# Interest-evolution recommender: GRU over history, attention softmax, attention-gated GRU, prediction MLP

A Trainium2 kernel in Tile, and a series of changes to it. Each change is traced through the code, then its result is given.

The batch of 1024 is split into two halves of 512 columns. `gru_phase` runs 100 GRU steps per half, with gates on TensorE into PSUM, sigmoid and tanh on ScalarE and updates on VectorE; hidden states are transposed into `kt` tiles, stored to the DRAM tensors `keys_d`, and weighted by a staged softmax into `pooled`. A value read at run time then selects one of three traced copies of `augru_phase`, which differ in the column widths per step. That phase gathers keys and attention weights from DRAM by index, runs the attention-gated GRU over single-slot PSUM pools, and finishes samples with `predict`. The framework derives every semaphore from the reads and writes of the tiles, DRAM tiles included, and a tile keeps its slot until its last traced access.

## The inputs

The reference program's inputs, by name, type and shape:

~~~text
r_user_embedding: float32 [1024, 128]
r_item_historical_embedding: float32 [1024, 100, 128]
r_item_embedding: float32 [1024, 128]
r_mask: int32 [1024, 100]
r_sequential_length: int32 [1024]
L0_rec_gru_Wih: float32 [384, 128]
L0_rec_gru_Whh: float32 [384, 128]
L0_rec_gru_bih: float32 [384]
L0_rec_gru_bhh: float32 [384]
L0_rec_att_W0: float32 [80, 512]
L0_rec_att_b0: float32 [80]
L0_rec_att_W1: float32 [40, 80]
L0_rec_att_b1: float32 [40]
L0_rec_att_W2: float32 [1, 40]
L0_rec_att_b2: float32 [1]
L0_rec_aug_Wr: float32 [128, 256]
L0_rec_aug_br: float32 [128]
L0_rec_aug_Wu: float32 [128, 256]
L0_rec_aug_bu: float32 [128]
L0_rec_aug_Wh: float32 [128, 256]
L0_rec_aug_bh: float32 [128]
L0_rec_ph_W0: float32 [200, 640]
L0_rec_ph_b0: float32 [200]
L0_rec_ph_W1: float32 [80, 200]
L0_rec_ph_b1: float32 [80]
L0_rec_ph_W2: float32 [1, 80]
L0_rec_ph_b2: float32 [1]
~~~

## The kernel

This version passes the check below. Parts that the changes do not touch are left out, as marked.

~~~python
from contextlib import ExitStack
import concourse.bass as bass
import concourse.tile as tile
from concourse import mybir
from concourse.bass import ts
from concourse.masks import make_identity
from concourse._compat import with_exitstack
F32 = mybir.dt.float32
BF16 = mybir.dt.bfloat16
I32 = mybir.dt.int32
U8 = mybir.dt.uint8
AF = mybir.ActivationFunctionType
ALU = mybir.AluOpType
AX = mybir.AxisListType
PSUM = bass.MemoryType.PSUM
DRAM = bass.MemoryType.DRAM
P = 128
B = 1024
T = 100
HB = 512
NH = B // HB
NG = B // P
GH = HB // P
R = 32
KH = HB // R
NK = B // R
A0, A1 = 80, 40
M0, M1 = 200, 80
MC = 100
QA, QB = (2, 3), (3, 2)
# ... lines 31 to 34 left out
SC = tuple(R * b + A1 - R for b in QB)
# ... lines 36 to 39 left out
ENDS = (*range(8, 81, 8), 86, 90, 93, 96, 98, T)
G = 4
WHOLE = 1
READ = [G] * WHOLE + [2 * G] * ((T - WHOLE * G) // (2 * G))
READ += [T - sum(READ)] * (sum(READ) < T)
FIRST = [sum(READ[:q]) for q in range(len(READ))]
AHEAD = 2
GATHER = 70
EIGHTH, LEAST = 8, 96
LINES = (((0, 2, 38), (16, 8, 41)), ((0, 40, 41),))
ROOM = [
# ... lines 51 to 53 left out
ALIVE = [[min(HB, 2 * -(-r // (2 * EIGHTH))) for r in room] for room in ROOM] + [[HB] * T]
WIDTHS = [[max(LEAST, n) for n in alive] for alive in ALIVE]
FREE_BANK, EARLY_BANKS, LATE_BANKS = 6, (2, 5, 6, 0), (3, 4, 1)
PR = P // NH
BQ = B // (P // R)
HALF_TIME = T // 2
@with_exitstack
def kernel_body(ctx: ExitStack, tc: tile.TileContext, a: dict, out: bass.AP):
    nc = tc.nc
    const = ctx.enter_context(tc.tile_pool(name="const", bufs=1))
    dram = ctx.enter_context(tc.tile_pool(name="dram", bufs=1, space=DRAM))
    keys_d = [
        dram.tile([B, n * P] if q < WHOLE else [NK * P, n * R], F32, name=f"keys_d{q}")
        for q, n in enumerate(READ)
    ]
    mask_d = dram.tile([T, B], BF16, name="mask_d")
    inv_d = dram.tile([B, 2], I32, name="inv_d")
    over_d = dram.tile([1, 1], I32, name="over_d")
    att_d = [dram.tile([T, HB], F32, name=f"att_d{i}") for i in range(NH)]
    pooled_d = [
        dram.tile([B, n], F32, name=f"pooled_d{j}") for j, n in enumerate((R, P - R))
    ]
    rlen_d = dram.tile([NG, P], F32, name="rlen_d")
    part_d = dram.tile([B, M0], F32, name="part_d")
    early_d = dram.tile([B, 1], F32, name="early_d")
    def load(name, shape, src=None, dt=F32):
        t = const.tile(shape, dt, name=name)
        nc.sync.dma_start(out=t, in_=a[name] if src is None else src)
        return t
    ident = const.tile([P, P], F32, name="ident")
    item = const.tile([P, B], F32, name="item")
    hist = const.tile([P, B], F32, name="hist")
    pooled = const.tile([P, NK, R], F32, name="pooled")
    idx = const.tile([P, GH, NH * 2], I32, name="idx")
    idx_k = const.tile([P, KH, NH], I32, name="idx_k")
    idx_p = const.tile([P, HB // PR], I32, name="idx_p")
    h3 = [const.tile([P, HB], F32, name=f"h3_{i}") for i in range(NH)]
    mid = ctx.enter_context(tc.tile_pool(name="mid", bufs=2))
    kx = ctx.enter_context(tc.tile_pool(name="kx", bufs=NH))
    later = {}
    def gather(dst, src, g, i):
        nc.gpsimd.indirect_dma_start(
            out=dst,
            out_offset=None,
            in_=src,
            in_offset=bass.IndirectOffsetOnAxis(ap=idx[:, g, 2 * i : 2 * i + 1], axis=0),
        )
    rows = {}
    def load_rows(q, i, width, tiles):
        n = READ[q]
        if q < WHOLE:
            r = rows[q, i] = tiles.tile([P, GH, n * P], F32, tag="once", name="rows")
            for g in range(GH):
                gather(r[:, g, :], keys_d[q], g, i)
                yield
            return
        parts, tag = (2, "kt") if tiles is kx else (1, "rows")
        some = [
            tiles.tile([P, KH // parts, n * R], F32, tag=tag, name="rows") for _ in range(parts)
        ]
        rows[q, i] = some
        for k in range(-(-width // R)):
            load_row(q, i, k)
            yield
    def load_row(q, i, k):
        some = rows[q, i]
        part, at = divmod(k, KH // len(some))
        r = some[part]
        if later.get("pace") is not None:
            nc.gpsimd.tensor_copy(r[:, at, 0:1], later["pace"])
        nc.gpsimd.indirect_dma_start(
            out=r[:, at, :],
            out_offset=None,
            in_=keys_d[q],
            in_offset=bass.IndirectOffsetOnAxis(ap=idx_k[:, k, i : i + 1], axis=0),
        )
    def all_of(steps):
        for _ in steps:
            pass
    def gru_phase(pools):
        wih = const.tile([P, 3, P], F32, name="wih")
        nc.sync.dma_start(out=wih, in_=a["wih"])
        xp = pools.enter_context(tc.tile_pool(name="xp", bufs=8))
        x_first = xp.tile([P, HB], F32, name="x")
# ... lines 138 to 140 left out
        x_second = xp.tile([P, HB], F32, name="x")
# ... lines 142 to 144 left out
        pre = pools.enter_context(tc.tile_pool(name="pre", bufs=1))
        brz = const.tile([P, 2], F32, name="brz")
        nc.gpsimd.memset(hist, 0.0)
        table = pre.tile([P, 1], F32, name="table")
        nc.scalar.activation(table, hist[:, 0:1], AF.Sigmoid)
        wk, wkq, wq, w12, bm = [], [], [], [], []
        for i in range(NH):
            for l, n in ((wk, "wk"), (wkq, "wkq"), (wq, "wq"), (w12, "w12_")):
                l.append(const.tile([P, P], F32, name=f"{n}{i}"))
                nc.gpsimd.memset(l[i], 0.0)
            bm.append(const.tile([P, 1], F32, name=f"bm{i}"))
            nc.gpsimd.memset(bm[i], 0.0)
        s_bs = []
        for j in range(2 * NH):
            s_bs.append(const.tile([P, HB], F32, name=f"s_b{j}"))
            nc.gpsimd.memset(s_bs[j], 0.0)
        q0 = pre.tile([P, B], F32, name="q0")
        hp = pools.enter_context(tc.tile_pool(name="hp", bufs=5))
        wp = pools.enter_context(tc.tile_pool(name="wp", bufs=2))
        sp = pools.enter_context(tc.tile_pool(name="sp", bufs=2))
        kp = pools.enter_context(tc.tile_pool(name="kp", bufs=3 * NH))
        ps = pools.enter_context(tc.tile_pool(name="ps", bufs=6, space=PSUM))
        pa = pools.enter_context(tc.tile_pool(name="pa", bufs=2, space=PSUM))
        idle = wp.tile([P, HB], F32, tag="kq", name="idle", bufs=2 * NH)
        nc.vector.memset(idle, 0.0)
        for _ in range(2):
            p = pa.tile([P, HB], F32, tag="a", name="pd")
# ... lines 172 to 191 left out
        def item_part():
            for i in range(NH):
                pq = ps.tile([P, HB], F32, tag="g", name="pq")
                nc.tensor.matmul(
                    pq, lhsT=wq[i], rhs=item[:, ts(i, HB)], start=True, stop=True
                )
                nc.scalar.activation(q0[:, ts(i, HB)], pq, AF.Identity, bias=bm[i])
        def load_later():
            once = dict(tag="once")
            mask_ti = mid.tile([T, B], I32, name="mask_ti", **once)
# ... lines 202 to 206 left out
            mask_tb = mid.tile([T, B], BF16, name="mask_tb", **once)
# ... lines 208 to 210 left out
            on = pre.tile([P, NK, T], U8, name="on")
            later["on"] = on
            for i in reversed(range(NH)):
                mask_i = mid.tile([P, KH, T], I32, name="mask_i", **once)
# ... lines 215 to 223 left out
            len_i = pre.tile([P, NG], I32, name="len_i")
            nc.sync.dma_start(out=len_i, in_=a["len_i"].rearrange("(g p) -> p g", p=P))
            step_i = pre.tile([P, T], I32, name="step_i")
            nc.gpsimd.iota(step_i, pattern=[[1, T]], base=0, channel_multiplier=0)
            ids = pre.tile([P, NG, 2], I32, name="ids")
            nc.gpsimd.iota(ids[:, :, 0], pattern=[[P, NG]], base=0, channel_multiplier=1)
            rooms = []
            for j, lines in enumerate(LINES):
                rooms.append(pre.tile([1, T], I32, name=f"room_i{j}"))
# ... lines 233 to 241 left out
            length = pre.tile([P, NG], F32, name="length")
            nc.scalar.copy(length, len_i)
            step = pre.tile([P, T], F32, name="step")
            nc.scalar.copy(step, step_i)
            own = pre.tile([P, NG], F32, name="own")
            nc.scalar.copy(own, ids[:, :, 0])
            room = []
            for j, room_i in enumerate(rooms):
                room.append(pre.tile([1, T], F32, name=f"room{j}"))
                nc.scalar.copy(room[-1], room_i)
            yield
            alive = mid.tile([P, NG, T], F32, name="alive", **once)
# ... lines 254 to 259 left out
            ones = pre.tile([P, 1], F32, name="ones")
            nc.gpsimd.memset(ones, 1.0)
            rlen = pre.tile([P, NG], F32, name="rlen")
            nc.vector.reciprocal(rlen, length)
            nc.sync.dma_start(out=rlen_d.rearrange("g p -> p g"), in_=rlen)
            len_r = mid.tile([P, B], I32, name="len_r", **once)
            nc.sync.dma_start(out=len_r, in_=a["len_i"].partition_broadcast(P))
            yield
            count = ps.tile([1, T], F32, tag="g", name="count")
# ... lines 269 to 272 left out
            over = pre.tile([1, len(LINES)], F32, name="over")
# ... lines 274 to 284 left out
            over_i = pre.tile([1, 1], I32, name="over_i")
# ... lines 286 to 288 left out
            order = mid.tile([P, B], F32, name="order", **once)
            nc.scalar.copy(order, len_r)
            yield
            row = mid.tile([P, B], F32, name="row", **once)
# ... lines 293 to 304 left out
            r3 = pre.tile([P, 1], F32, name="r3")
            quarter = pre.tile([P, 1], F32, name="quarter")
# ... lines 307 to 315 left out
            place = pre.tile([P, NG], F32, name="place")
# ... lines 317 to 324 left out
            rank = pre.tile([P, NG], F32, name="rank")
            rank_i = pre.tile([P, NG], I32, name="rank_i")
            for g in range(NG):
                above = mid.tile([P, B], F32, name="above", **once)
# ... lines 329 to 356 left out
            place_i = pre.tile([P, KH, NH, 2], I32, name="place_i")
            len_k = pre.tile([P, NK], I32, name="len_k")
# ... lines 359 to 369 left out
            last = pre.tile([P, NK], F32, name="last")
            nc.scalar.copy(last, len_k)
            column = pre.tile([P, R], F32, name="column")
            nc.vector.tensor_scalar(column, step[:, :R], quarter, None, ALU.add)
            yield
            used = pre.tile([P, NK, R], U8, name="used")
# ... lines 376 to 400 left out
        class Half:
# ... lines 402 to 413 left out
            def load(self, t, again=False):
                if t or again:
                    x = xp.tile([P, HB], F32, name="x")
                    nc.sync.dma_start(out=x, in_=a["hist_x"][t][:, self.cols])
                    self.x[t] = x
            def load_mask(self, t):
                m = xp.tile([P, HB], BF16, name="m")
                nc.sync.dma_start(
                    out=m, in_=mask_d[t, self.cols].partition_broadcast(P)
                )
                self.m[t] = m
            def history(self, t):
                acc = hist[:, self.cols]
                x, m = self.x[t], self.m.pop(t)
                d = wp.tile([P, HB], F32, tag="kw", name="xm")
                nc.gpsimd.tensor_mul(d, x, m)
                nc.gpsimd.tensor_add(acc, acc, d)
            def gru(self, t, after_gate, after_sum):
                x = self.x[t]
                h = self.h[t - 1] if t else hist[:, self.cols]
                hn = hp.tile([P, HB], F32, tag="h", name="hn")
                self.h[t] = hn
                def gate(g, parts):
                    p = ps.tile([P, HB], F32, tag="g", name=f"ps{g}")
                    for j, (w, v) in enumerate(parts):
                        for q in range(P // R):
                            nc.tensor.matmul(
# ... lines 441 to 445 left out
                            )
                    return p
                both = ((wih, x), (whh, h)) if t else ((wih, x),)
                pr = gate(0, both)
                r = wp.tile([P, HB], F32, tag="r", name="r")
                nc.scalar.activation(r, pr, AF.Sigmoid, bias=brz[:, 0:1])
                after_gate()
                if t:
                    ph = gate(2, ((whh, h),))
                pi = gate(2, ((wih, x),))
                pz = gate(1, both)
                u = wp.tile([P, HB], F32, tag="u", name="u")
# ... lines 458 to 466 left out
                else:
                    nc.vector.tensor_scalar_mul(u, r, bhh[:, 2:3])
                nc.vector.tensor_add(pi, pi, u)
                nc.scalar.activation(pi, pi, AF.Tanh, bias=bih[:, 2:3])
                nc.scalar.activation(pz, pz, AF.Sigmoid, bias=brz[:, 1:2])
                after_sum()
                d = wp.tile([P, HB], F32, tag="d", name="d")
                nc.vector.tensor_sub(d, h, pi)
                nc.vector.tensor_mul(d, pz, d)
                nc.vector.tensor_add(pi, pi, d)
                self.copy = hn, pi
                if t == T - 1 and self.i:
                    self.keep()
                kq = wp.tile([P, HB], F32, tag="kq", name="kq", bufs=2 * NH)
                nc.vector.tensor_mul(kq, pi, item[:, self.cols])
                self.first[t] = hn, kq
            def keep(self):
                if self.copy is not None:
                    nc.scalar.copy(*self.copy)
                    self.copy = None
            def transpose(self, t):
                q, n = divmod(t, G)
                h = self.h.pop(t) if t < T - 1 else self.h[t]
                if n == 0:
                    self.kt[q] = (kx if q % 4 == 1 else kp).tile(
                        [P, KH, G, R], F32, tag="kt", name="kt"
                    )
                kt = self.kt[q]
                nc.vector.transpose(kt[:, :, n, :], h.rearrange("p (k r) -> p k r", r=R))
                if q < WHOLE:
                    to = keys_d[q][self.cols, :].rearrange(
                        "(k r) (n a c) -> n a r k c", r=R, n=G, c=R
                    )
                    for p in range(P // R):
                        nc.sync.dma_start(
                            out=to[n, p], in_=kt[p * R : (p + 1) * R, :, n, :]
                        )
                elif n == G - 1 and t < T - 1:
                    self.store(q)
            def store(self, q):
                row, part = divmod(q - WHOLE, 2)
                nc.sync.dma_start(
                    out=keys_d[WHOLE + row].rearrange("(k p) m -> p k m", p=P)[
                        :, self.ks, ts(part, G * R)
                    ],
                    in_=self.kt[q].rearrange("p k n c -> p k (n c)"),
                )
            def pool(self, count, eng):
                while count and self.todo:
                    e, n, t = self.todo.pop(0)
                    count -= t is not None
                    acc = pooled[:, self.ks, :]
                    psum = eng is nc.vector and e[1] is not None
                    w = e[psum][:, self.ks, n].unsqueeze(2).to_broadcast(acc.shape)
                    if t is None:
                        eng.tensor_mul(acc, acc, w)
                        continue
                    k = self.kt[t // G][:, :, t % G, :]
                    if t == 0:
                        eng.tensor_mul(acc, k, w)
                    else:
                        if psum:
                            d = blocked(banks["kw"])
                        else:
                            d = wp.tile([P, KH, R], F32, tag="kw", name="kw")
                        eng.tensor_mul(d, k, w)
                        eng.tensor_add(acc, acc, d)
                    if t is not None and t % G == G - 1:
                        del self.kt[t // G]
            def load_features(self):
                self.rlen = xp.tile([P, HB], F32, tag="x", name="rlen")
                nc.sync.dma_start(
                    out=self.rlen,
                    in_=rlen_d.rearrange("g p -> (g p)")[self.cols].partition_broadcast(P),
                )
                self.user = xp.tile([P, HB], F32, tag="x", name="user")
                nc.sync.dma_start(out=self.user, in_=a["user"][:, self.cols])
            def cross_features(self):
                acc = hist[:, self.cols]
                nc.gpsimd.tensor_mul(acc, acc, self.rlen)
                self.cross = xp.tile([P, HB], F32, tag="x", name="cross")
                nc.gpsimd.tensor_mul(self.cross, item[:, self.cols], acc)
            def features(self, g):
                if g == 0:
                    self.part = kp.tile([P, GH, M0], F32, tag="kt", name="part")
                b = slice(self.i * HB + g * P, self.i * HB + (g + 1) * P)
                comb = (
                    self.user[:, ts(g, P)], item[:, b], hist[:, b], self.cross[:, ts(g, P)]
                )
                p = banks["f"][g % 2][:, :M0]
                for c, v in enumerate(comb):
                    nc.tensor.matmul(
                        p,
                        lhsT=v,
                        rhs=later["m0"][:, c, :],
                        start=(c == 0),
                        stop=(c == len(comb) - 1),
                    )
                yield
                nc.scalar.copy(self.part[:, g, :], p)
                if g == GH - 1:
                    nc.sync.dma_start(
                        out=part_d[self.cols, :].rearrange("(g p) f -> p g f", p=P),
                        in_=self.part,
                    )
                yield
        def blocked(t):
            return t.rearrange("p (k r) -> p k r", r=R)
# ... lines 575 to 577 left out
        def attend(t):
            p = left[t] = [pa.tile([P, HB], F32, tag="a", name="pm") for _ in halves]
            old = [half.mv if t else hist[:, half.cols] for half in halves]
            k_rows = slice(0 if t <= T else 2 * R, P)
            def pack(i, q, w, v, start, stop):
                s = ts(q, R)
                nc.tensor.matmul(p[i][s, :], lhsT=w[:, s], rhs=v, start=start, stop=stop)
            def first(i, q, j):
                if t < T:
                    w = (wk, wkq)[j][i]
                    pack(i, q, w, halves[i].first[t][j], j == 0 and q != QB[i], j == 1)
            def more(i, q):
                pack(i, q, w12[i][k_rows, :], old[i][k_rows, :], True, q == QA[i] or t >= T)
            for turn in range(2 * NH):
                i, j = divmod(turn, 2)
                for q in range(2):
                    first(i, q, j)
                if i == 0:
                    for q in range(2, P // R):
                        more((QA, QB)[j].index(q), q)
                else:
                    for q in range(2, P // R):
                        first(QB.index(q), q, j)
        blocks = [0, *ENDS]
        soft = {"stages": [], "exp": None, "j": 0}
        def take(t):
            if t < 0:
                return
            p = left.pop(t)
            rows = slice(0 if t < T else 2 * R, P)
            sums = []
            for half in halves:
                if t < T:
                    sums.append(wp.tile([P, HB], F32, name="f"))
                    nc.vector.tensor_add(sums[-1], p[half.i], q0[:, half.cols])
            for half in halves:
                half.mv = wp.tile([P, HB], F32, name="mv", bufs=4)
                to, of, bias = half.mv[rows, :], p[half.i][rows, :], bm[half.i][rows, :]
                if t < T:
                    nc.scalar.activation(to, sums[half.i], AF.Relu)
                else:
                    nc.scalar.activation(to, of, AF.Relu, bias=bias)
            s, j = t - 2, soft["j"]
            if s < 0:
                return
            for half in halves:
                nc.sync.dma_start(
                    out=s_bs[NH * (j % 2) + half.i].rearrange("(p r) f -> p r f", r=R)[
                        :, s - blocks[j], :
                    ],
                    in_=half.mv[SC[half.i] : SC[half.i] + 1, :]
                    .unsqueeze(1)
                    .to_broadcast([1, P // R, HB]),
                )
            if s == blocks[j + 1] - 1:
                softmax()
        def softmax():
# ... lines 635 to 640 left out
            e = sp.tile([P, NK, 2 * G + 1], F32, name="e", bufs=3)
# ... lines 642 to 647 left out
            top = sp.tile([P, NK], F32, name="top", bufs=3)
            den = sp.tile([P, NK], F32, name="den", bufs=3)
# ... lines 650 to 652 left out
            def scores(i):
                ks = ts(i, KH)
                if banks:
                    pt = blocked(banks["pt"])
                else:
                    pt = pa.tile([P, KH, R], F32, tag="a", name="pt")
                nc.vector.transpose(
                    pt, s_bs[NH * (j % 2) + i].rearrange("p (k r) -> p k r", r=R)
                )
                nc.vector.tensor_mul(e[:, ks, :n], pt[:, :, :n], on[:, ks, :])
# ... lines 663 to 674 left out
            def exponents():
                nc.scalar.activation(e[:, :, :rows], e[:, :, :rows], AF.Exp)
            def sums():
                nc.vector.tensor_mul(e[:, :, :n], e[:, :, :n], on)
                nc.vector.tensor_reduce(den_n, e[:, :, :n], AX.X, ALU.add)
                if j:
                    old = sp.tile([P, NK], F32, name="old")
# ... lines 682 to 697 left out
        def stage(count=1):
            for _ in range(count):
                if soft["stages"]:
                    soft["stages"].pop(0)()
        def exponents():
            if soft["exp"] is not None:
                soft["exp"]()
                soft["exp"] = None
        def nothing():
            pass
# ... lines 708 to 710 left out
        def gather_early(n):
            for _ in range(n):
                next(more_early)
        late, again, early_from = 6, 24, 84
        for s in range(T):
# ... lines 716 to 719 left out
            def loads():
                for half in halves:
# ... lines 722 to 726 left out
                    if s == T - AHEAD:
                        half.load_features()
                if more_history and due == 0:
                    halves[i].load(n, again=True)
                    halves[i].load_mask(n)
            def after_gate():
                halves[1].keep()
                if s:
                    take(s - 2)
                loads()
            staged = None
            for half in halves:
                half.gru(
                    s,
                    after_gate if half.i == 0 else halves[0].keep,
                    (lambda: half.transpose(s - 1)) if s else nothing,
                )
                if half.i == 0:
                    staged = bool(soft["stages"])
                    stage(0 if last else 1)
            exponents()
            if s == 0:
                attention_weights()
            else:
                if not staged:
                    next(rest, None)
                if s == 1:
                    item_part()
                attend(s - 1)
            for n_x in range(s + (s > early_from), min(s + (s >= early_from), T - 1) + 1):
                for half in halves:
                    if n_x >= late:
                        half.history(n_x)
            for half in halves:
                if last:
                    half.cross_features()
            if s == T - 2:
                gather_early(4)
            for half in halves:
                half.pool(2 if len(half.todo) > 7 or s >= 92 else 1, nc.gpsimd)
                if s >= GATHER:
                    next(early[half.i], None)
            if more_history and due == 2:
                halves[i].history(n)
        all_of(rest)
        b = [ps.tile([P, HB], F32, tag="g", name="last") for _ in range(6)]
        banks.update(e=[b[0], b[5]], kw=b[4], pt=b[3], f=[b[1], b[2]])
        features = [half.features(g) for half in halves for g in range(GH)]
        def some(*these):
            for f in these:
                next(features[f])
        gather_early(4)
        some(0, 1)
        take(T - 2)
        attend(T - 1)
        stage(2)
        weights = soft["e"][0]
        exponents()
        some(0, 1)
        some(2, 3)
        take(T - 1)
        some(2, 3)
        attend(T)
        some(4)
        for half in halves:
            half.transpose(T - 1)
        stage()
        n = ENDS[-3] - ENDS[-4] + 1
        copy = banks["e"][0][:, : NK * n].rearrange("p (k n) -> p k n", n=n)
        nc.vector.tensor_copy(copy, weights[:, :, :n])
        for half in halves:
            half.todo = [
                ((w[0], copy if w[0] is weights else None), n, t) for w, n, t in half.todo
            ]
        halves[0].pool(T, nc.gpsimd)
        halves[1].pool(1, nc.vector)
        stage()
        take(T)
        some(4)
        attend(T + 1)
        some(5, 6)
        stage()
        take(T + 1)
        exponents()
        some(5, 6)
        some(7)
        for half in halves:
            half.store((T - 1) // G)
        halves[1].pool(T, nc.vector)
        stage()
        gather_early(3)
        halves[0].pool(T, nc.gpsimd)
        some(7)
        stage(2)
        exponents()
        stage()
        halves[0].pool(T, nc.gpsimd)
        halves[1].pool(T, nc.vector)
        gather_early(3)
        for half in reversed(halves):
            t = blocked(s_bs[NH * (soft["j"] % 2) + half.i])
            nc.vector.tensor_mul(t, later["used"][:, half.ks, :], pooled[:, half.ks, :])
            first, others = (
                d[half.cols, :].rearrange("(k r) (p c) -> p r k c", r=R, c=R) for d in pooled_d
            )
            nc.sync.dma_start(out=first[0], in_=t[:R])
            later["att", half.i] = [
                (others[p - 1], t[p * R : (p + 1) * R]) for p in range(1, P // R)
            ]
        for to, t in later["att", 1]:
            nc.sync.dma_start(out=to, in_=t)
    def augru_phase(pools, widths, alive):
        qp = pools.enter_context(tc.tile_pool(name="qp3", bufs=4 * NH))
        fp = pools.enter_context(tc.tile_pool(name="fp3", bufs=NH))
        wp = pools.enter_context(tc.tile_pool(name="wp3", bufs=3))
        sp = pools.enter_context(tc.tile_pool(name="sp3", bufs=2))
        kp = pools.enter_context(tc.tile_pool(name="kp3", bufs=4))
        ps = [
            pools.enter_context(tc.tile_pool(name=f"ps3_{n}", bufs=1, space=PSUM))
            for n in range(7)
        ]
        pa = pools.enter_context(tc.tile_pool(name="pa3", bufs=1, space=PSUM))
        wr, wu, wh = later["wr"], later["wu"], later["wh"]
        keys, att, opened, resets, states = {}, {}, {}, {}, {}
        later["pace"] = None
        ring = [*LATE_BANKS, *EARLY_BANKS]
        def bank(name, n=None):
            if n is None:
                n = ring.pop(0)
                ring.append(n)
            return ps[n].tile([P, HB], F32, tag="g", name=name)
        def first_step(i):
            k = keys.pop((0, i))
            gates = []
            for j, (n, f) in enumerate((("u", AF.Sigmoid), ("h", AF.Tanh))):
                if j:
                    p = pa.tile([P, HB], F32, tag="a", name=f"p{n}")
                else:
                    p = bank(f"p{n}", FREE_BANK)
                nc.tensor.matmul(p, lhsT=later["w" + n][:, 1, :], rhs=k, start=True, stop=True)
                gate = fp.tile([P, HB], F32, name=f"first_{n}")
                nc.scalar.activation(gate, p, f, bias=later["b" + n])
                gates.append(gate)
            return gates
        def gather_weights(i):
            r = wp.tile([P, GH, P], F32, tag="att_r", name="att_r", bufs=2)
            for g in range(GH):
                gather(r[:, g, :R], pooled_d[0], g, i)
            return r
        def gather_more():
            for i in range(NH):
                for g in range(GH):
                    r = sorted_rows[i][:, g, R:]
                    nc.gpsimd.tensor_copy(r[:, 0:1], later["pace"])
                    gather(r, pooled_d[1], g, i)
                    yield
        def weight_row(t, i, p):
            for g in range(GH):
                nc.tensor.matmul(
                    p[:, ts(g, P)],
                    lhsT=sorted_rows[i][:, g, t : t + 1].to_broadcast([P, P]),
                    rhs=ident,
                    start=True,
                    stop=True,
                )
        def first_state(i, p):
            weight_row(0, i, p)
            u, h = gates[i]
            nc.vector.tensor_mul(p, p, u)
            nc.vector.tensor_mul(h3[i], p, h)
        def first_weights(i, p):
            weight_row(1, i, p)
            at = att[1, i] = wp.tile([P, HB], F32, name="at", bufs=6)
            nc.scalar.copy(at, p)
        def store_weights(i, p, t0=0, t1=R):
            n = t1 - t0
            for g in range(GH):
                nc.tensor.transpose(p[:n, ts(g, P)], sorted_rows[i][:, g, t0:t1], ident)
            rows_t = wp.tile([P, HB], F32, tag="att_t", name="att_t", bufs=2)
            nc.vector.tensor_copy(rows_t[:n, :], p[:n, :])
            nc.sync.dma_start(out=att_d[i][t0:t1], in_=rows_t[:n, :])
            if t0 == 0:
                load_att(2, i)
        def load_att(t, i):
            w = widths[t]
            at = wp.tile([P, HB], F32, name="at", bufs=6)
            nc.sync.dma_start(
                out=at[:, :w], in_=att_d[i][t, :w].partition_broadcast(P)
            )
            att[t, i] = at
        def load_key(t, i, n=None):
            q = max(j for j, first in enumerate(FIRST) if first <= t)
            w, m, r = widths[t], t - FIRST[q], rows[q, i]
            k = qp.tile([P, HB], F32, name="k3")
            if q < WHOLE:
                p = pa.tile([P, HB], F32, tag="a", name="pk3") if n is None else bank("pk3", n)
                for g in range(-(-w // P)):
                    nc.tensor.transpose(p[:, ts(g, P)], r[:, g, ts(m, P)], ident)
                nc.scalar.copy(k[:, :w], p[:, :w])
            else:
                w, n = -(-w // R), KH // len(r)
                for j, part in enumerate(r):
                    u = min(w - j * n, n)
                    if u > 0:
                        nc.vector.transpose(
                            k.rearrange("p (k r) -> p k r", r=R)[:, j * n : j * n + u, :],
                            part[:, :u, ts(m, R)],
                        )
            keys[t, i] = k
        def open_gates(t, i, banks=(None,) * 3):
            k = keys.pop((t, i))[:, : widths[t]]
            for m, name, n in zip((wr, wh, wu), ("pr", "ph", "pu"), banks):
                p = opened[t, i, name] = bank(name, n)[:, : widths[t]]
                nc.tensor.matmul(p, lhsT=m[:, 1, :], rhs=k, start=True, stop=False)
        def close_gate(t, i, name, m, v):
            p = opened.pop((t, i, name))
            nc.tensor.matmul(p, lhsT=m[:, 0, :], rhs=v, start=False, stop=True)
            return p
        def open_state(t, i):
            r, u, rest = resets.pop((t, i))
            ph = close_gate(t, i, "ph", wh, r)
            c = wp.tile([P, HB], F32, name="c3")[:, : widths[t]]
            nc.scalar.activation(c, ph, AF.Tanh, bias=later["bh"])
            states[i] = u, c, rest, h3[i][:, : widths[t]]
        def half_step(t, i):
            w, h = widths[t], h3[i][:, : widths[t]]
            before, after = ((t - 1, 1), (t, 1)) if i == 0 else ((t, 0), (t + 1, 0))
            if before in resets:
                open_state(*before)
            pr = close_gate(t, i, "pr", wr, h)
            pu = close_gate(t, i, "pu", wu, h)
            nc.scalar.activation(pr, pr, AF.Sigmoid, bias=later["br"])
            nc.scalar.activation(pu, pu, AF.Sigmoid, bias=later["bu"])
            state = states.pop(1 - i, None)
            if state is not None:
                nc.vector.tensor_mul(state[0], state[0], state[1])
            r = wp.tile([P, HB], F32, name="r3")[:, :w]
            nc.vector.tensor_mul(r, h, pr)
            if state is not None:
                nc.vector.tensor_sub(state[3], state[0], state[2])
            if t == 1 and i == 0:
                store_weights(0, pa.tile([P, HB], F32, tag="a", name="pw"))
                first_state(1, spare)
            elif t == 1:
                first_weights(1, spare)
            nc.vector.tensor_mul(pu, pu, att.pop((t, i))[:, :w])
            rest = wp.tile([P, HB], F32, name="rest")[:, :w]
            nc.vector.scalar_tensor_tensor(
                out=rest, in0=pu, scalar=1.0, in1=h, op0=ALU.subtract, op1=ALU.mult
            )
            later["pace"] = rest[:, 0:1]
            resets[t, i] = r, pu, rest
            if after[0] < T and (*after, "pr") not in opened:
                open_gates(*after)
            if t == 1 and i:
                store_weights(1, spare)
            if t + 2 < T:
                load_att(t + 2, i)
            if t == FIRST[1] - 1:
                load_key(t + 1, i)
            if FIRST[1] - 2 < t < T - 2:
                load_key(t + 2, i)
        def last_state(i):
            u, c, rest, h = states.pop(i)
            nc.vector.tensor_mul(u, u, c)
            nc.vector.tensor_sub(h, u, rest)
        def predict(g, last=False):
# ... lines 994 to 996 left out
            def of_pool(name):
                return bank(name) if last else pa.tile([P, HB], F32, tag="a", name=name)
            def rows_of(out_ap, in_ap, o, i):
                nc.gpsimd.indirect_dma_start(
                    out=out_ap,
                    out_offset=o and bass.IndirectOffsetOnAxis(ap=idx_p[:, g : g + 1], axis=0),
                    in_=in_ap,
                    in_offset=i and bass.IndirectOffsetOnAxis(ap=idx_p[:, g : g + 1], axis=0),
                )
            part = sp.tile([P, M0], F32, tag=f"part_{tag}", name="part3")
            rows_of(part, part_d, None, True)
            yield
            f0 = sp.tile([MC, n, P], F32, name="f0")
            p0 = [of_pool("p0") for _ in range(n if last else 1)]
            p0 = [p0[j if last else 0][:MC, ts(0 if last else j, P)] for j in range(n)]
            def of_part(j):
                nc.tensor.matmul(
                    p0[j], lhsT=part[:, ts(j, MC)], rhs=ident, start=True, stop=False
                )
            def of_state(j, i):
                nc.tensor.matmul(
                    p0[j][:, ts(i, PR)],
                    lhsT=m0[:, 4, ts(j, MC)],
                    rhs=h3[i][:, ts(g, PR)],
                    start=False,
                    stop=i == NH - 1,
                )
# ... lines 1024 to 1047 left out
            f1 = sp.tile([M1, P], F32, name="f1")
# ... lines 1049 to 1053 left out
            y = sp.tile([P, 1], F32, name="y")
# ... lines 1055 to 1059 left out
            for q in range(P // R):
                nc.tensor.matmul(
# ... lines 1062 to 1064 left out
                    start=True,
                    stop=True,
                )
            all_y = later["all_y"]
# ... lines 1069 to 1073 left out
        def last_places():
            own = sp.tile([P, 1], F32, name="own3", bufs=1)
            nc.gpsimd.tensor_copy(own, idx_p[:, 0:1])
            later["places"] = []
            for i in range(NH):
                row = wp.tile([P, HB], F32, tag="att_r", name="places", bufs=2)
                nc.gpsimd.iota(
                    row,
                    pattern=[[1, HB]],
                    base=i * HB,
                    channel_multiplier=0,
                    allow_small_or_imprecise_dtypes=True,
                )
                nc.gpsimd.tensor_scalar(row, row, own, None, ALU.is_equal)
                later["places"].append(row)
        def earlier_results():
            later["all_y"] = wp.tile([P, BQ], F32, tag="att_t", name="all_y", bufs=2)
            nc.sync.dma_start(
                out=later["all_y"],
                in_=early_d.rearrange("(q c) o -> q (o c)", c=BQ)
                .unsqueeze(1)
                .to_broadcast([P // R, R, BQ]),
            )
        def gathers(q):
            for i in range(NH):
                yield from load_rows(q, i, widths[FIRST[q]], kp)
        def spread(q):
            ahead = 3 if widths[FIRST[q]] > HB // 2 else 4
            n = NH * -(-widths[FIRST[q]] // R)
            return spread_over(n, NH * (FIRST[q] - FIRST[q - 1] + 1 - ahead))
        def spread_over(n, slots):
            done = [-(-j * n // slots) for j in range(slots + 1)]
            return [b - a for a, b in zip(done, done[1:])]
        for i in range(NH):
            load_key(0, i, (None, FREE_BANK)[i])
        gates = [first_step(i) for i in range(NH)]
        for i in range(NH):
            load_key(1, i, (FREE_BANK, None)[i])
        for to, t in later["att", 0]:
            nc.scalar.dma_start(out=to, in_=t)
        sorted_rows = [gather_weights(i) for i in range(NH)]
        for k in range(14, KH):
            load_row(1, 0, k)
        for i in range(NH):
            load_key(2, i, (FREE_BANK, None)[i])
        open_gates(1, 1, EARLY_BANKS)
        open_gates(1, 0, LATE_BANKS)
        for i in range(NH):
            load_key(3, i)
        spare = bank("spare", EARLY_BANKS[-1])
        first_state(0, pa.tile([P, HB], F32, tag="a", name="first"))
        first_weights(0, spare)
        ahead = load_rows(1, 1, widths[FIRST[1]], kp)
        due = spread_over(-(-widths[FIRST[1]] // R), NH * (FIRST[1] - 2))
        more = gather_more()
        jobs, final = [], None
        for t in range(1, T):
            if t + 1 in FIRST[1:-1]:
                all_of(ahead)
                ahead, due = gathers(FIRST.index(t + 1) + 1), spread(FIRST.index(t + 1) + 1)
            for i in range(NH):
                half_step(t, i)
                for _ in range(due.pop(0) if due else 0):
                    next(ahead, None)
                if t > FIRST[1]:
                    next(more, None)
                if t == FIRST[2]:
                    store_weights(i, pa.tile([P, HB], F32, tag="a", name="pw"), R, T)
                for n, job in enumerate(list(jobs)):
                    job[0] += 1
                    if n == 0 and job[0] > 2 * G and next(job[1], job) is job:
                        jobs.remove(job)
            left = alive[t + 1] if t + 1 < T else 0
            for g in range(1, HB // PR):
                if left <= g * PR < alive[t]:
                    jobs.append([0, predict(g)])
                    if left:
                        next(jobs[-1][1])
            if t == T - G:
                final = predict(0, last=True)
                next(final)
            if t == HALF_TIME:
                last_places()
        for _, job in jobs:
            all_of(job)
        earlier_results()
        open_state(T - 1, 1)
        next(final)
        last_state(1)
        all_of(final)
    with ExitStack() as pools, tc.manual_schedule():
        gru_phase(pools)
    def augru(n):
        with ExitStack() as pools, tc.manual_schedule():
            augru_phase(pools, WIDTHS[n], ALIVE[n])
    over = nc.values_load(over_d, min_val=0, max_val=len(LINES))
    with tc.If(over > 0) as many:
        with tc.If(over < 2) as fits:
            augru(1)
        with fits.Else():
            augru(2)
    with many.Else():
        augru(0)
def _laid_out(np, r):
    def blocks(w, k):
        return w.reshape(w.shape[0], k, -1).transpose(2, 1, 0)
    def gates(w):
        return w.reshape(3, P, P).transpose(2, 0, 1)
    w = {k[len("L0_rec_") :]: v for k, v in r.items() if k.startswith("L0_rec_")}
    d = {
# ... lines 1184 to 1211 left out
    }
    return {k: np.ascontiguousarray(v) for k, v in d.items()}
def kernel(**inputs):
    import numpy as _np
# ... lines 1216 to 1222 left out
    for name, v in laid.items():
        arrays[f"in_{name}"] = v
        args[name] = nc.dram_tensor(
            f"in_{name}", v.shape, _mybir.dt.from_np(v.dtype), kind="ExternalInput"
        ).ap()
    out = nc.dram_tensor("out_0", (B,), F32, kind="ExternalOutput").ap()
# ... lines 1229 to 1233 left out
~~~

## The check

Each version is built for the chip and then run in the instruction-level simulator with its race detector on. The run must end, and the outputs must be finite and agree with the reference within bounds. A version can fail by a data race (a PSUM bank conflict among them), a semaphore race, a deadlock, NaN or inf, wrong values, a read of memory that it has not written, or a refusal by the build. The simulator fills memory that was never written with NaN and refuses most reads of bytes that still belong to an earlier tile. Tile gives a tile its slot at its first write; tiles of one tag take their slots in the order in which the code first writes them, while other ready work may be reordered; a deadlock over slots is found when the kernel is built.

## Change 1, to the kernel above

~~~diff
--- before.py
+++ after.py
@@ -810,13 +810,13 @@
         exponents()
         some(5, 6)
         some(7)
-        for half in halves:
-            half.store((T - 1) // G)
         halves[1].pool(T, nc.vector)
         stage()
         gather_early(3)
         halves[0].pool(T, nc.gpsimd)
         some(7)
+        for half in halves:
+            half.store((T - 1) // G)
         stage(2)
         exponents()
         stage()
@@ -1109,8 +1109,6 @@
         gates = [first_step(i) for i in range(NH)]
         for i in range(NH):
             load_key(1, i, (FREE_BANK, None)[i])
-        for to, t in later["att", 0]:
-            nc.scalar.dma_start(out=to, in_=t)
         sorted_rows = [gather_weights(i) for i in range(NH)]
         for k in range(14, KH):
             load_row(1, 0, k)
@@ -1135,6 +1133,9 @@
                 half_step(t, i)
                 for _ in range(due.pop(0) if due else 0):
                     next(ahead, None)
+                if t == FIRST[1] - 2:
+                    for to, of in later["att", i]:
+                        nc.sync.dma_start(out=to, in_=of)
                 if t > FIRST[1]:
                     next(more, None)
                 if t == FIRST[2]:
~~~

The change issues `half.store((T - 1) // G)` after the second `some(7)`, and moves half 0's `later["att", 0]` stores into the step loop, where both halves' lists go out on the sync queue at `t == FIRST[1] - 2`. Two things are to be checked: whether `kt[(T - 1) // G]` still exists in each half at the later `store`, and whether every write of `pooled_d[1]` lands before `gather_more` reads it.

`half.transpose(T - 1)` completes `kt[24]` before either position of the call. Only `pool` drops it, by `del self.kt[t // G]`, on taking step 99. That step's softmax is called by `take(T + 1)`, where `s` is 99, and no `stage` stands between it and the next `exponents()`, so its `Exp` falls to the `exponents()` after `stage(2)`. The pools ahead of the moved call find no entry for step 99 and only read `kt`. Both `part` tiles, the last of tag `"kt"` in `kp`, are first written before the call, so no later tile of that tag waits for this slot.

Each `later["att", i]` holds three blocks of 32 columns by 512 rows, so the two lists fill `pooled_d[1]`. Half 0's goes out at `t == FIRST[1] - 2`, step 2; half 1's at the end of `gru_phase` and again at step 2, from the same `const` tile. `more` first advances at `t > FIRST[1]`, step 5. Writes and reads of the DRAM tile are tracked, so every gather waits until those stores have completed.

Verdict: it passes the check.

Result: the version passed the check.

## Change 2, on top of change 1

~~~diff
--- before.py
+++ after.py
@@ -833,8 +833,6 @@
             later["att", half.i] = [
                 (others[p - 1], t[p * R : (p + 1) * R]) for p in range(1, P // R)
             ]
-        for to, t in later["att", 1]:
-            nc.sync.dma_start(out=to, in_=t)
     def augru_phase(pools, widths, alive):
         qp = pools.enter_context(tc.tile_pool(name="qp3", bufs=4 * NH))
         fp = pools.enter_context(tc.tile_pool(name="fp3", bufs=NH))
~~~

The change deletes the loop at the end of `gru_phase` that stored `later["att", 1]`, leaving the stores in the step loop of `augru_phase`. Two things are to be checked: whether every row of `pooled_d[1]` is written in each branch before `gather_more` gathers from it, and whether half 1's `s_b` tile still holds the weighted `pooled` values when the store at `t == FIRST[1] - 2` reads it.

`others` is split into three blocks of 32 columns, and `d[half.cols, :]` gives each half its 512 rows. `for half in reversed(halves):` fills `later["att", half.i]` for both halves. The step loop runs both `i` at every `t`, and at `t == FIRST[1] - 2`, step 2, it issues both lists: six stores, 1024 rows by 96 columns. Iterating a list leaves it in place, so each of the three traced branches holds all six. `next(more, None)` stands under `t > FIRST[1]`, so the first gather is traced at step 5. Its read of `pooled_d[1]` is tracked behind the six writes and waits for their completion.

The `s_b` tiles come from `const`, which is entered on `ctx` with one slot per name and outlives `gru_phase`. `take(T + 1)` is the last call that fills them; `nc.vector.tensor_mul(t, later["used"][:, half.ks, :], pooled[:, half.ks, :])` follows it. `s_bs` is a local list of `gru_phase`; `augru_phase` reaches the tile through `later["att", 1]`, as a DMA source. The store therefore reads the product.

Verdict: it passes the check.

Result: the version passed the check.

## Change 3, on top of change 2

~~~diff
--- before.py
+++ after.py
@@ -810,13 +810,13 @@
         exponents()
         some(5, 6)
         some(7)
+        for half in halves:
+            half.store((T - 1) // G)
         halves[1].pool(T, nc.vector)
         stage()
         gather_early(3)
         halves[0].pool(T, nc.gpsimd)
         some(7)
-        for half in halves:
-            half.store((T - 1) // G)
         stage(2)
         exponents()
         stage()
@@ -833,7 +833,8 @@
             later["att", half.i] = [
                 (others[p - 1], t[p * R : (p + 1) * R]) for p in range(1, P // R)
             ]
-    def augru_phase(pools, widths, alive):
+    def augru_phase(pools):
+        widths = [HB] * T
         qp = pools.enter_context(tc.tile_pool(name="qp3", bufs=4 * NH))
         fp = pools.enter_context(tc.tile_pool(name="fp3", bufs=NH))
         wp = pools.enter_context(tc.tile_pool(name="wp3", bufs=3))
@@ -937,7 +938,7 @@
                 p = opened[t, i, name] = bank(name, n)[:, : widths[t]]
                 nc.tensor.matmul(p, lhsT=m[:, 1, :], rhs=k, start=True, stop=False)
         def close_gate(t, i, name, m, v):
-            p = opened.pop((t, i, name))
+            p = opened.pop((t, i, name))[:, : widths[t]]
             nc.tensor.matmul(p, lhsT=m[:, 0, :], rhs=v, start=False, stop=True)
             return p
         def open_state(t, i):
@@ -1116,55 +1117,70 @@
         open_gates(1, 0, LATE_BANKS)
         for i in range(NH):
             load_key(3, i)
-        spare = bank("spare", EARLY_BANKS[-1])
-        first_state(0, pa.tile([P, HB], F32, tag="a", name="first"))
-        first_weights(0, spare)
-        ahead = load_rows(1, 1, widths[FIRST[1]], kp)
-        due = spread_over(-(-widths[FIRST[1]] // R), NH * (FIRST[1] - 2))
-        more = gather_more()
-        jobs, final = [], None
-        for t in range(1, T):
-            if t + 1 in FIRST[1:-1]:
-                all_of(ahead)
-                ahead, due = gathers(FIRST.index(t + 1) + 1), spread(FIRST.index(t + 1) + 1)
-            for i in range(NH):
-                half_step(t, i)
-                for _ in range(due.pop(0) if due else 0):
-                    next(ahead, None)
-                if t == FIRST[1] - 2:
-                    for to, of in later["att", i]:
-                        nc.sync.dma_start(out=to, in_=of)
-                if t > FIRST[1]:
-                    next(more, None)
-                if t == FIRST[2]:
-                    store_weights(i, pa.tile([P, HB], F32, tag="a", name="pw"), R, T)
-                for n, job in enumerate(list(jobs)):
-                    job[0] += 1
-                    if n == 0 and job[0] > 2 * G and next(job[1], job) is job:
-                        jobs.remove(job)
-            left = alive[t + 1] if t + 1 < T else 0
-            for g in range(1, HB // PR):
-                if left <= g * PR < alive[t]:
-                    jobs.append([0, predict(g)])
-                    if left:
-                        next(jobs[-1][1])
-            if t == T - G:
-                final = predict(0, last=True)
-                next(final)
-            if t == HALF_TIME:
-                last_places()
-        for _, job in jobs:
-            all_of(job)
-        earlier_results()
-        open_state(T - 1, 1)
-        next(final)
-        last_state(1)
-        all_of(final)
+        kept = [(d, dict(d)) for d in (keys, att, opened, resets, states)]
+        order = list(ring)
+        def steps(fits, alive):
+            nonlocal widths, spare
+            widths = fits
+            for d, old in kept:
+                d.clear()
+                d.update(old)
+            ring[:] = order
+            later["pace"] = None
+            spare = bank("spare", EARLY_BANKS[-1])
+            first_state(0, pa.tile([P, HB], F32, tag="a", name="first"))
+            first_weights(0, spare)
+            ahead = load_rows(1, 1, widths[FIRST[1]], kp)
+            due = spread_over(-(-widths[FIRST[1]] // R), NH * (FIRST[1] - 2))
+            more = gather_more()
+            jobs, final = [], None
+            for t in range(1, T):
+                if t + 1 in FIRST[1:-1]:
+                    all_of(ahead)
+                    ahead, due = gathers(FIRST.index(t + 1) + 1), spread(FIRST.index(t + 1) + 1)
+                for i in range(NH):
+                    half_step(t, i)
+                    for _ in range(due.pop(0) if due else 0):
+                        next(ahead, None)
+                    if t == FIRST[1] - 2:
+                        for to, of in later["att", i]:
+                            nc.sync.dma_start(out=to, in_=of)
+                    if t > FIRST[1]:
+                        next(more, None)
+                    if t == FIRST[2]:
+                        store_weights(i, pa.tile([P, HB], F32, tag="a", name="pw"), R, T)
+                    for n, job in enumerate(list(jobs)):
+                        job[0] += 1
+                        if n == 0 and job[0] > 2 * G and next(job[1], job) is job:
+                            jobs.remove(job)
+                left = alive[t + 1] if t + 1 < T else 0
+                for g in range(1, HB // PR):
+                    if left <= g * PR < alive[t]:
+                        jobs.append([0, predict(g)])
+                        if left:
+                            next(jobs[-1][1])
+                if t == T - G:
+                    final = predict(0, last=True)
+                    next(final)
+                if t == HALF_TIME:
+                    last_places()
+            for _, job in jobs:
+                all_of(job)
+            earlier_results()
+            open_state(T - 1, 1)
+            next(final)
+            last_state(1)
+            all_of(final)
+        spare = None
+        return steps
     with ExitStack() as pools, tc.manual_schedule():
         gru_phase(pools)
+    pools = ctx.enter_context(ExitStack())
+    with tc.manual_schedule():
+        steps = augru_phase(pools)
     def augru(n):
-        with ExitStack() as pools, tc.manual_schedule():
-            augru_phase(pools, WIDTHS[n], ALIVE[n])
+        with tc.manual_schedule():
+            steps(WIDTHS[n], ALIVE[n])
     over = nc.values_load(over_d, min_val=0, max_val=len(LINES))
     with tc.If(over > 0) as many:
         with tc.If(over < 2) as fits:
~~~

The change hoists the opening of `augru_phase` out of the `If`, traces only `steps` in each branch, and moves the last key `store` earlier. Two things are to be checked: whether tiles first written before the `If` keep their slots until their reads in every branch, and whether `kept`, `ring`, `rows` and `spare` give each traced branch the state the opening left.

`open_gates(1, 0, LATE_BANKS)` now stands before the `If` and puts `pr` of step 1, half 0, into bank 3: pool `ps3_3`, tag `"g"`, one slot. `kept` hands this same tile to every branch, so `half_step(1, 0)` closes and reads it in `augru(1)`, `augru(2)` and `augru(0)`. A tile is released after all its accessors, here after the third branch.

In `augru(1)`, `half_step(1, 0)` finds `(1, 1)` already open. `half_step(1, 1)` has `(2, 0)` next and calls `open_gates`, whose first `bank` pops 3 from `ring`. One slot exists and one is held. It is freed after the reads in `augru(0)`; those follow `augru(1)`; `augru(1)` waits for this matmul. The circle is closed.

The second place holds: dictionaries and `ring` are restored, `rows[1, 1]` and `spare` made anew. A second circle lies in `last_places`, which wants both `att_r` slots while `sorted_rows` keeps them for later branches. It comes at step 50, the first at step 1.

Verdict: it deadlocks.

Result: the version deadlocked.

~~~text
DeadlockException: Deadlock detected!
Tile pr_14867 (needed by I-14868, InstMatmult from kernel.py::939) is waiting for a slot of tag 'g' of pool 'ps3_3' (bufs=1); all of that tag's slots are held by pr_14750.
If the tiles on a line above must be live at the same time, raise bufs= for their tag or give some of them another tag.
  line 1244, in kernel: with _tile.TileContext(nc) as tc:
~~~

## Change 4, on top of change 2

~~~diff
--- before.py
+++ after.py
@@ -1107,6 +1107,8 @@
         gates = [first_step(i) for i in range(NH)]
         for i in range(NH):
             load_key(1, i, (FREE_BANK, None)[i])
+        for to, t in later["att", 0]:
+            nc.scalar.dma_start(out=to, in_=t)
         sorted_rows = [gather_weights(i) for i in range(NH)]
         for k in range(14, KH):
             load_row(1, 0, k)
~~~

The change adds a scalar-queue store of `later["att", 0]` before `gather_weights`, while the step loop's sync-queue store of that list stays. Two things are to be checked: whether half 0's `s_b` tile holds the same values at both reads, and whether both writes of those `pooled_d[1]` rows are ordered with each other and before the gathers of `gather_more`.

The pairs in `later["att", 0]` name slices of one `s_bs` tile of `const`, a pool entered on `ctx`. Its last writer is `nc.vector.tensor_mul(t, later["used"][:, half.ks, :], pooled[:, half.ks, :])` at the end of `gru_phase`. In `augru_phase` the tile is reached through the list, as a DMA source, and iterating the list does not consume it. The scalar store and the sync store read the same product.

Both write rows 0 to 511 of `pooled_d[1]`, three blocks of 32 columns: the added one before `gather_weights`, the other at step 2. Two queues give no order. The Trainium skill, page "DMA: Bandwidth & Descriptors", states that only the completion semaphore orders two DMAs. The framework tracks write after write on the DRAM tile, so the sync store waits for the scalar store's completion. `gather_weights` reads `pooled_d[0]`, another tensor. `more` first advances at `t > FIRST[1]`, step 5, and its gathers wait for both stores and for half 1's at step 2.

Verdict: it passes the check.

Result: the version passed the check.

## Change 5, to the kernel above

~~~diff
--- before.py
+++ after.py
@@ -480,6 +480,7 @@
                 kq = wp.tile([P, HB], F32, tag="kq", name="kq", bufs=2 * NH)
                 nc.vector.tensor_mul(kq, pi, item[:, self.cols])
                 self.first[t] = hn, kq
+                self.copy = hn, pi
             def keep(self):
                 if self.copy is not None:
                     nc.scalar.copy(*self.copy)
@@ -770,24 +771,23 @@
                 halves[i].history(n)
         all_of(rest)
         b = [ps.tile([P, HB], F32, tag="g", name="last") for _ in range(6)]
-        banks.update(e=[b[0], b[5]], kw=b[4], pt=b[3], f=[b[1], b[2]])
+        banks.update(e=[b[0], b[1]], kw=b[3], pt=b[2], f=[b[4], b[5]])
         features = [half.features(g) for half in halves for g in range(GH)]
         def some(*these):
             for f in these:
                 next(features[f])
         gather_early(4)
-        some(0, 1)
+        halves[1].keep()
         take(T - 2)
         attend(T - 1)
         stage(2)
         weights = soft["e"][0]
         exponents()
         some(0, 1)
-        some(2, 3)
         take(T - 1)
-        some(2, 3)
+        some(0, 1)
         attend(T)
-        some(4)
+        some(2)
         for half in halves:
             half.transpose(T - 1)
         stage()
~~~

The change sets `self.copy` again after `kq`, calls `halves[1].keep()` in the tail, reassigns the six `last` banks, and reorders and drops some `some` calls. Two things are to be checked: whether `pi` still owns its `ps` slot when the added `keep` reads it, and whether each generator in `features` is advanced twice, so that all of `part` and `part_d` is written.

At step 99 half 1 runs `self.keep()`, which clears `copy`; the added line sets it again, so the tail's `halves[1].keep()` copies `pi` into `hn` a second time. `pi` holds one of six `"g"` slots of `ps`. The six `last` tiles are requested earlier, but a slot is given at the first write, and those writes come no earlier than `stage(2)`, behind the copy. `pi` still owns its slot.

A generator's first advance does the matmuls, its second `nc.scalar.copy(self.part[:, g, :], p)`. Generators 0, 1, 5, 6 and 7 get two advances, 2 and 4 one, 3 none. Generator 4 is half 1's `g == 0`: it makes `part` and never copies block 0. Generator 7, with `g == GH - 1`, stores all of `in_=self.part`. Block 0, 200 floats per partition, was not written in this tile; its bytes belong to the `kt` tile that had the slot before, and the read is refused.

Half 0's `part` is never stored, but `part_d` is read only later, in `predict`.

Verdict: it reads memory that it has not written, or goes out of bounds.

Result: the version read memory that it had not written, or went out of bounds.

~~~text
RuntimeError: Attempt to read data for sbuf tensor part_14477 (id: 2411) accessed memory that's potentially conflicting with
  - kt_12855 (line 492, id: 2142)
~~~

## Change 6, on top of change 2

~~~diff
--- before.py
+++ after.py
@@ -810,6 +810,8 @@
         exponents()
         some(5, 6)
         some(7)
+        for half in halves:
+            half.store((T - 1) // G)
         halves[1].pool(T, nc.vector)
         stage()
         gather_early(3)
~~~

The change adds a call of `half.store((T - 1) // G)` for both halves after the first `some(7)`, keeping the call after the second. Two things are to be checked: whether `kt[(T - 1) // G]` is complete at the first call and still present at the second, and whether the two writes of the same `keys_d` columns are ordered with each other and before the gathers.

`half.transpose(T - 1)` writes step 99, the fourth of `kt[24]`, before the first `store`. Between the two calls run `halves[1].pool(T, nc.vector)` and `halves[0].pool(T, nc.gpsimd)`, which only read `kt` and drop a group on taking its fourth step. Step 99's softmax is called by `take(T + 1)`, with no `stage` before the next `exponents()`, so its `Exp` falls to the `exponents()` after `stage(2)`, behind the second `store`. No pool takes step 99 before that, so `kt[24]` is present and unchanged at both calls, and the second access keeps its slot.

Both calls write columns 128 to 255 of `keys_d[12]` from the same tile, on the sync queue. The queue alone gives no order: the Trainium skill, page "DMA: Bandwidth & Descriptors", states that completion is not FIFO per issuing engine. The framework tracks write after write on the DRAM tile and makes the second store wait for the first one's completion. `gathers(12)` starts at `t` 83 of the step loop and waits for both.

Verdict: it passes the check.

Result: the version passed the check.
